# A change to a kernel

A Trainium2 kernel in raw Bass. Each change is traced through the code before it is run; then its result is given, and at the end why.

## The inputs

From the reference program:

~~~python
kernel_name = 'mk_conv_attn_hybrid_d2_conv_nchw512_r2_a7524b'
~~~

The reference program's inputs, by name, type and shape:

~~~text
x: float32 [2, 256, 32, 32]
L0_conv_norm_w: float32 [256]
L0_conv_norm_b: float32 [256]
L0_conv_wq: float32 [256, 256]
L0_conv_bq: float32 [256]
L0_conv_wk: float32 [256, 256]
L0_conv_bk: float32 [256]
L0_conv_wv: float32 [256, 256]
L0_conv_bv: float32 [256]
L0_conv_wp: float32 [256, 256]
L0_conv_bp: float32 [256]
L1_attn_Wq: float32 [256, 256]
L1_attn_bq: float32 [256]
L1_attn_Wk: float32 [256, 256]
L1_attn_bk: float32 [256]
L1_attn_Wv: float32 [256, 256]
L1_attn_bv: float32 [256]
L1_attn_Wo: float32 [256, 256]
L1_attn_bo: float32 [256]
L1_ffn_Wg: float32 [256, 8]
L1_ffn_bg: float32 [8]
L1_ffn_W1: float32 [8, 256, 384]
L1_ffn_b1: float32 [8, 384]
L1_ffn_W2: float32 [8, 384, 256]
L1_ffn_b2: float32 [8, 256]
~~~

## The kernel

This version passes the check below. Parts that the changes do not touch are left out, as marked.

~~~python
from contextlib import ExitStack
import numpy as np
import concourse.bass as bass
from concourse import mybir
ALU = mybir.AluOpType
ACT = mybir.ActivationFunctionType
AX_X = mybir.AxisListType.X
F32 = mybir.dt.float32
F16 = mybir.dt.float16
U32 = mybir.dt.uint32
U8 = mybir.dt.uint8
P = 128
B = 2
C = 256
CC = C // P
N = 1024
NT = N // P
HALF = N // 2
QUARTER = N // 4
HEADS = 8
BH = B * HEADS
# ... lines 22 to 28 left out
TT = T // P
TILES = 2 * TT + E - 1
# ... lines 31 to 39 left out
def dft_constants():
    k = np.arange(P)
    def rows(freq, length, last):
# ... lines 43 to 51 left out
    o0, io0 = rows(1 + 2 * k, HALF, False)
    o1, io1 = rows(1 + 2 * (k + P), HALF, False)
    e, ie = rows(2 + 4 * k, QUARTER, False)
    z, iz = rows(4 * k, QUARTER, True)
# ... lines 56 to 84 left out
def conv_attn_moe_kernel(nc, g, out):
    with ExitStack() as ctx:
        def sb(name, shape, dt=F32):
            return ctx.enter_context(nc.sbuf_tensor(name, shape, dt))
        def sem(name):
            return ctx.enter_context(nc.semaphore(name))
# ... lines 91 to 98 left out
        ps = ctx.enter_context(nc.psum_tensor("ps", [P, 8, 512], F32))
        psS = ps[:, 0:2, :].rearrange("p a n -> p (a n)")
        psV = ps[:, 2:6, :].rearrange("p a n -> p (a n)").rearrange("p (j c) -> p j c", c=C)
# ... lines 102 to 106 left out
        ident, blockdiag = const[:, 0:P], const[:, P:2 * P]
# ... lines 108 to 166 left out
        CROSS_PARTS = (((0, 2), (2, 4)), ((0, 2), (2, 3), (3, 4)))
# ... lines 168 to 222 left out
        def bank(f):
            return ps[:, bank_of(f), :]
# ... lines 225 to 228 left out
        filled, v_taken, a_taken, high_made = sem("filled"), sem("v_taken"), sem("a_taken"), sem("high_made")
        sums_full, sums_taken = sem("sums_full"), sem("sums_taken")
# ... lines 231 to 234 left out
        s_full, s_exp = sem("s_full"), sem("s_exp")
        x_in = [sem(f"x_in{q}") for q in range(B * CC)]
        w_in, aw_in, small_in, late_in, const_in, fwd_in = sem("w_in"), sem("aw_in"), sem("small_in"), sem("late_in"), sem("const_in"), sem("fwd_in")
        inv32_in = sem("inv32_in")
        rows_ready, mean_ready, spread_ready, affine_ready = sem("rows_ready"), sem("mean_ready"), sem("spread_ready"), sem("affine_ready")
        h32_ready, h0_high, h0_low, h1_high, h1_low = sem("h32_ready"), sem("h0_high"), sem("h0_low"), sem("h1_high"), sem("h1_low")
        bias_ready, p_high, p_low, u_ready = sem("bias_ready"), sem("p_high"), sem("p_low"), sem("u_ready")
        var_ready, rstd_ready, xf32_ready, xf_high, xf_ready = (sem(n) for n in ("var_ready", "rstd_ready", "xf32_ready", "xf_high", "xf_ready"))
        spec_ready, peak_ready, exp_ready, weight_ready = (sem(n) for n in ("spec_ready", "peak_ready", "exp_ready", "weight_ready"))
        y_ready, cx_half = [sem(f"y_ready{b}") for b in range(B)], sem("cx_half")
        shift_ready = sem("shift_ready")
        yn_ready, biased = sem("yn_ready"), sem("biased")
        even_ready = sem("even_ready")
        crossed = sem("crossed")
        v_step = sem("v_step")
        root_ready = sem("root_ready")
        out_sem = sem("out_sem")
        consts_made = sem("consts_made")
        ACTV = nc.scalar.activation
        V, PL, PE = nc.vector, nc.gpsimd, nc.tensor
# ... lines 255 to 259 left out
        before, all_ones = (const16[:, k * P:(k + 1) * P] for k in range(2))
# ... lines 261 to 280 left out
        gt = small_b[:, P:P + 4 * TT].rearrange("p (k j) -> p k j", k=4)
        cum = small_b[:, P + 4 * TT:P + 4 * TT + 4 * E].rearrange("p (k e) -> p k e", k=4)
        rt = view(work, 0, [5, TT * E], F32)
        oh = view(work, 3, [3, TT * E], F16)
        oh32 = view(work, 4, [2, TT * E], F32)
        slot = view(work, 5, [3, 2 * TT], F32)
        slot16 = view(work, 5.375, [2, 2 * TT], F16)
        slot_u = view(work, 5.5, [3, 2 * TT], F32).bitcast(U32)
        onehot_p = view(tiles, 8, [P, 2 * TT], F16)
        hot = view(tiles, 5, [TILES, 2 * TT], F16)
        onehot_t = view(tiles, 0, [TILES, 2 * TT], F16)
        pf, at_row = view(work, 6, [5, TILES], F32), view(work, 7.75, [3, TILES], F32)
        idx = sb("idx", [P, 2, TILES], U32)
        ended = view(work, 7, [TILES * E], F16)
        gx = view(late, 0, [6, C], F32)
        hf = view(late, 6, [3, HC * P], F32)
        xT = view(late, 11, [2, 2, CC * P], F16)
        ysb = view(late, 17, [4, C], F32)
        psx = [ps[:, 0, 0:CC * P], ps[:, 1, 0:CC * P]]
        psh = [ps[:, 2, 0:HC * P], ps[:, 3, 0:HC * P]]
        psy = [ps[:, 4, 0:C], ps[:, 5, 0:C]]
        ygot = [view(tiles, 0, [TT, C], F32), view(work, 0, [TT, C], F32)]
        outT = view(l0, 32, [B * CC, N], F32)
        tt = t1.rearrange("p b j c -> p (b j) c")
        wg_in, ffn_in, b1_in, b2_in = sem("wg_in"), sem("ffn_in"), sem("b1_in"), sem("b2_in")
        stage_in, we_high, we_low = [sem(f"stage_in{i}") for i in range(3)], sem("we_high"), sem("we_low")
        w2_in, row_out = sem("w2_in"), sem("row_out")
        gate_ready, gexp_ready, choice_ready, perm_part, idx_ready, where_ready = (
            sem(n) for n in ("gate_ready", "gexp_ready", "choice_ready", "perm_part", "idx_ready", "where_ready"))
        gates_ready = sem("gates_ready")
        OUT_PAIRS = ((0, 1), (2, 3), (4, 5), (6,), (7,))
        hot_weighed = sem("hot_weighed")
        gathered = [sem(f"gathered{k}") for k in range(6)]
        scattered = [sem(f"scattered{k}") for k in range(4)]
# ... lines 315 to 321 stand in the diff
            return ps[:, n, :].rearrange("p (k t) -> p k t", k=CC)
        block = ctx.enter_context(nc.Block())
        @block.sync
        def _(sp):
            for b in range(B):
                for k in range(CC):
                    sp.dma_start(x_sb[b][:, k, :], g["x"][b].rearrange("(k p) a b -> k p (a b)", p=P)[k]).then_inc(x_in[b * CC + k], 16)
                if b == 0:
                    sp.dma_start(const[:, :], g["const_f32"]).then_inc(const_in, 16)
                    for n, name in enumerate(["L0_conv_norm_w", "L0_conv_norm_b", "L0_conv_bq", "L0_conv_bk", "L0_conv_bv"]):
                        sp.dma_start(cols[:, n, :], g[name].rearrange("(k p) -> p k", p=P), allow_slow_non_contiguous=True).then_inc(small_in, 16)
            for i, name in enumerate(["fwd_hi", "fwd_lo"]):
                sp.dma_start(fwd[i][:, :], g[name]).then_inc(fwd_in, 16)
            sp.dma_start(wg_sb[:, :, :], g["L1_ffn_Wg"].rearrange("(k p) e -> p k e", p=P)).then_inc(wg_in, 16)
            sp.dma_start(inv32[:, :], g["inv_f32"]).then_inc(inv32_in, 16)
            sp.wait_ge(sums_full, B * NT)
            for e in range(E):
                sp.dma_start(b1_sb[:, E - 1 - e, :], g["L1_ffn_b1"][e].rearrange("(k p) -> p k", p=P), allow_slow_non_contiguous=True).then_inc(b1_in, 16)
            def first_load(e):
                if e >= 3:
                    sp.wait_ge(we_low, e - 2)
                sp.dma_start(stage[e % 3].rearrange("p (k h) -> p k h", k=CC),
                             g["L1_ffn_W1"][e].rearrange("(k p) h -> p k h", p=P)).then_inc(stage_in[e % 3], 16)
            def second_load(e):
                sp.dma_start(experts[:, E - 1 - e, CC * H:].rearrange("p (k h) -> p k h", k=HC),
                             g["L1_ffn_W2"][e].rearrange("(k p) h -> p k h", p=P)).then_inc(w2_in, 16)
            for e in range(3):
                first_load(e)
            for e in range(4):
                second_load(e)
            sp.wait_ge(u_ready, B * NT)
            sp.dma_start(const16, g["const_f16"]).then_inc(ffn_in, 16)
            sp.dma_start(route_f32, g["route_f32"]).then_inc(ffn_in, 16)
            for e in range(3, 8):
                first_load(e)
            for e in range(4, 8):
                second_load(e)
            sp.wait_ge(spec_ready, B)
            for e in range(E):
                sp.dma_start(b2_all[:, E - 1 - e, :], g["L1_ffn_b2"][e].partition_broadcast(P)).then_inc(b2_in, 16)
            wait_taken(sp, FIRST["I1"] + 3)
            sp.dma_start(numbers, g["numbers_f16"]).then_inc(ffn_in, 16)
            for b in range(B):
                sp.wait_ge(yn_ready, b + 1)
                sp.dma_start(xrows.rearrange("(p j) c -> p j c", p=P)[:, b * NT:(b + 1) * NT, :], yn[b][:, :, :]).then_inc(row_out, 16)
            for c in range(2):
                for k in range(4):
                    sp.wait_ge(scattered[k], 16 * len(range(k, TILES - 1 + c, 4)))
                for q in range(8):
                    sp.dma_start(ygot[c][:, 2 * q:2 * q + 2, :],
# ... lines 372 to 380 stand in the diff
        def _(pool):
            PL.memset(half_neg[:, :], -0.5).then_inc(consts_made, 1)
            PL.memset(mean_of_all[:, :], 1.0 / C).then_inc(consts_made, 1)
            pool.dma_start(bp_all[:, :], g["L0_conv_bp"].partition_broadcast(P)).then_inc(late_in, 16)
            pool.dma_start(bo_all[:, :], g["L1_attn_bo"].partition_broadcast(P)).then_inc(late_in, 16)
            pool.dma_start(bg_all[:, :], g["L1_ffn_bg"].partition_broadcast(P)).then_inc(late_in, 16)
            for n, name in enumerate(["bq", "bk", "bv"]):
                pool.dma_start(qkv_row[:, n * C:(n + 1) * C], g[f"L1_attn_{name}"].rearrange("(a n) -> a n", a=1)).then_inc(late_in, 16)
            pool.wait_ge(consts_made, 2)
            def group_root(b):
                wait_taken(pool, fills(f"gn{b}")[1])
                PL.tensor_tensor(gn[:, 3, b * CC:(b + 1) * CC], gn[:, 5, b * CC:(b + 1) * CC], half_neg[:, 0:CC], ALU.pow).then_inc(root_ready, 1)
            group_root(0)
            pool.wait_ge(h0_high, 1)
            PL.tensor_tensor(h[0][1][:, 0, :], h32[:, 0, :], h[0][0][:, 0, :], ALU.subtract).then_inc(h0_low, 1)
            def rstd(n, b, js=slice(0, NT)):
                pool.wait_ge(var_ready, n + 1)
                PL.tensor_tensor(trs[b][:, 1, js], trs[b][:, 0, js], half_neg[:, js], ALU.pow).then_inc(rstd_ready, 1)
            for n in range(B * NT):
                if n in (4, 5):
                    k = n - 4
                    pool.wait_ge(h1_high, k + 1)
                    PL.tensor_tensor(h[1][1][:, k, :], h32[:, k, :], h[1][0][:, k, :], ALU.subtract).then_inc(h1_low, 1)
                for half in range(2):
                    s = slice(half * HALF, (half + 1) * HALF)
                    pool.wait_ge(p_high, 2 * n + half + 1)
                    if n >= 2:
                        pool.wait_ge(sums_full, n - 1)
                    PL.tensor_tensor(Pt[1][:, n % 2, s], prob[:, n % 2, s], Pt[0][:, n % 2, s], ALU.subtract).then_inc(p_low, 1)
                if n == 1:
                    group_root(1)
                if n == 9:
                    rstd(0, 0)
            def cross_products(b):
                for first, last in CROSS_PARTS[b]:
                    wait_taken(pool, fills(f"Q{b}")[4 * last - 2])
                    a = slice(first, last)
# ... lines 418 to 423 left out
            rstd(3, 1, slice(0, NT // 2))
            rstd(4, 1, slice(NT // 2, NT))
            pool.wait_ge(row_out, 16 * B)
            pool.wait_ge(idx_ready, 1)
            for i in range(TILES + 7):
# ... lines 429 to 435 left out
                if s >= 0:
                    pool.wait_ge(y_taken, s + 1)
                    pool.indirect_dma_start(yrows, bass.IndirectOffsetOnAxis(idx[:, 1, s:s + 1], 0), ysb[:, s % 4, :], None).then_inc(scattered[s % 4], 16)
        @block.scalar
        def _(act):
# ... lines 441 to 446 left out
            def make_high(f, dst, src, **kw):
                act.wait_ge(filled, f + 1)
                ACTV(dst, src, ACT.Identity, **kw).then_inc(high_made, 1)
            def take(f, dst, src, **kw):
                act.wait_ge(filled, f + 1)
                ACTV(dst, src, ACT.Identity, **kw).then_inc(a_taken, 1)
# ... lines 453 to 455 left out
            def normalise(b):
# ... lines 457 to 459 left out
                for k in range(CC):
                    q = b * CC + k
                    ACTV(h32[:, k, :], x_sb[b][:, k, :], ACT.Identity, bias=gn[:, 7, q:q + 1],
                         scale=gn[:, 6, q:q + 1]).then_inc(h32_ready, 1)
# ... lines 464 to 472 left out
            def xf_hi(b):
                for i, part in enumerate((slice(0, 4), slice(4, 8))):
                    act.wait_ge(xf32_ready, 2 * b + i + 1)
                    ACTV(xf[0][:, part, :], xf32[b][:, part, :], ACT.Identity).then_inc(xf_high, 1)
# ... lines 477 to 483 left out
            def delays():
                act.wait_ge(peak_ready, 1)
                ACTV(dspace[2][0:BH, :], dspace[0][0:BH, :], ACT.Exp, bias=top[:, 16:17], scale=1.0 / (N * DK)).then_inc(exp_ready, 1)
            def first_high(e):
# ... lines 488 to 490 left out
                ACTV(first_16[:, E - 1 - e, 0:CC * H], stage[e % 3], ACT.Identity).then_inc(we_high, 1)
            def even_copies(b):
                if b:
                    act.wait_ge(y_ready[b], 2)
                for m in range(CC):
                    f = fills(f"I{b}")[m]
                    act.wait_ge(filled, f + 1)
                    ACTV(ehalf[b][:, m, 0:QUARTER], bank(f)[:, QUARTER:512], ACT.Identity).then_inc(even_ready, 1)
            def normal_rows(b):
                act.wait_ge(shift_ready, b + 1)
                for j in range(NT):
                    if b and j == NT // 2:
                        act.wait_ge(shift_ready, b + 2)
                    last = ACTV(yn[b][:, j, :], t1[:, b, j, :], ACT.Identity, bias=trs[b][:, 2, j:j + 1], scale=trs[b][:, 1, j:j + 1])
# ... lines 505 to 511 left out
            make_high(f, A[0].rearrange("p k c -> p (k c)"), bank(f), scale=ATT_SCALE)
# ... lines 513 to 516 left out
            for n in range(B * NT):
# ... lines 518 to 530 left out
                for half in range(2):
                    s = slice(half * HALF, (half + 1) * HALF)
                    ACTV(prob[:, n % 2, s], psS[:, s], ACT.Exp, bias=sm[:, 2, n:n + 1], accum_out=part[:, half, n:n + 1]).then_inc(s_exp, 1)
                if n >= 2:
                    act.wait_ge(sums_full, n - 1)
                for half in range(2):
                    s = slice(half * HALF, (half + 1) * HALF)
                    act.wait_ge(s_exp, 2 * n + half + 1)
                    ACTV(Pt[0][:, n % 2, s], prob[:, n % 2, s], ACT.Identity).then_inc(p_high, 1)
                if n == 2:
                    normalise(1)
                if n in (3, 4):
                    act.wait_ge(h32_ready, CC + n - 2)
                    ACTV(h[1][0][:, n - 3, :], h32[:, n - 3, :], ACT.Identity).then_inc(h1_high, 1)
# ... lines 545 to 555 left out
            first_high(3)
            take_qkv(1, range(5, 7))
            first_high(4)
            take_qkv(1, range(7, NT))
            turned_tokens(1)
            for e in range(5, E):
                first_high(e)
            delays()
            even_copies(0)
            even_copies(1)
            normal_rows(0)
            normal_rows(1)
            act.wait_ge(gate_ready, 1)
            ACTV(gt[:, 1, :], gt[:, 0, :], ACT.Exp).then_inc(gexp_ready, 1)
            ACTV(part[:, 0, 0:1], half_neg[:, 0:1], ACT.Gelu)
            act.wait_ge(b1_in, 16 * E)
            act.wait_ge(where_ready, 1)
            for i in range(TILES + 1):
                if i < TILES:
                    act.wait_ge(x_turned, i + 1)
                    if i >= 2:
                        act.wait_ge(hid_full, i - 1)
                    ACTV(xT[:, i % 2, 0, :], psx[i % 2], ACT.Identity).then_inc(x_high_made, 1)
                s = i - 1
                if s < 0:
                    continue
                expert = act.value_load(where[0:1, s:s + 1], min_val=0, max_val=E - 1)
                act.wait_ge(hid_full, s + 1)
                if s >= 3:
                    act.wait_ge(y_full, s - 2)
                for m in range(HC):
                    last = ACTV(hf[:, s % 3, m * P:(m + 1) * P], psh[s % 2][:, m * P:(m + 1) * P], ACT.Gelu,
# ... lines 588 to 596 stand in the diff
            def step(ins):
                steps[0] += 1
                ins.then_inc(v_step, 1)
                dve.wait_ge(v_step, steps[0])
            def full(f):
                dve.wait_ge(filled, f + 1)
            def low(f, dst, src, hi, scalar=1.0, op0=ALU.mult):
                full(f)
                dve.wait_ge(high_made, high_count(f))
                V.scalar_tensor_tensor(out=dst, in0=src, scalar=scalar, in1=hi, op0=op0, op1=ALU.subtract).then_inc(v_taken, 1)
            V.memset(ones[:, :], 1.0)
            step(V.memset(dc_row[:, :], 0.0))
            V.memset(dc_row[:, 0:1], float(N)).then_inc(rows_ready, 1)
            def channel_stats(b):
                for q in range(b * CC, (b + 1) * CC):
                    dve.wait_ge(x_in[q], 16)
                    for s in range(2):
                        last = V.bn_stats(bn[:, q, s, :], x_sb[b][:, q % CC, s * 512:(s + 1) * 512])
                    step(last)
                    last = V.bn_aggr(mv[:, q, :], bn[:, q, :, :].rearrange("p a b -> p (a b)"))
                last.then_inc(mean_ready, 1)
            def group_mean(b):
                q = slice(b * CC, (b + 1) * CC)
                f = fills(f"gn{b}")[0]
                full(f)
                V.tensor_copy(gn[:, 1, q], bank(f)[:, 0:CC]).then_inc(v_taken, 1)
                wait_taken(dve, f)
                step(V.tensor_tensor(gn[:, 2, q], mv[:, q, 0], gn[:, 1, q], ALU.subtract))
                step(V.tensor_tensor(gn[:, 4, q], gn[:, 2, q], gn[:, 2, q], ALU.mult))
                V.tensor_tensor(gn[:, 4, q], gn[:, 4, q], mv[:, q, 1], ALU.add).then_inc(spread_ready, 1)
            def group_affine(b):
                q = slice(b * CC, (b + 1) * CC)
# ... lines 629 to 671 left out
            def z_low(b, m, halves=range(2)):
                for half in halves:
                    f = FIRST[f"G{b}_{m}"] + half
                    s = slice(half * 512, (half + 1) * 512)
# ... lines 676 to 720 left out
            def token_shift(n, b, js=slice(0, NT)):
# ... lines 722 to 734 left out
            def xf_low(b):
                for i, part in enumerate((slice(0, 4), slice(4, 8))):
                    dve.wait_ge(xf_high, 2 * b + i + 1)
                    V.tensor_tensor(xf[1][:, part, :], xf32[b][:, part, :], xf[0][:, part, :], ALU.subtract).then_inc(xf_ready, 1)
            def x_low(b, m, parts=range(2)):
                for k in parts:
                    f = FIRST[f"D{b}_{m}"] + k
                    s = slice(k * 512, (k + 1) * 512)
                    low(f, xhat[1][:, m, s], bank(f), xhat[0][:, m, s])
            def cross_spectrum(b, parts):
                for part in parts:
                    first, last = CROSS_PARTS[b][part]
                    made = 2 * (len(CROSS_PARTS[0]) * b + part)
                    wait_taken(dve, fills(f"Q{b}")[4 * last - 2])
                    a, ah = slice(first, last), slice(first * HEADS, last * HEADS)
# ... lines 750 to 771 left out
            def delays():
                hs = slice(0, BH)
# ... lines 774 to 796 left out
                V.tensor_scalar(by_sum[:, :], ident[hs, hs], top[:, 18:19], None, ALU.mult).then_inc(weight_ready, 1)
# ... lines 798 to 818 left out
            def add_out_bias(b, parts=range(2)):
                for part in (slice(4 * i, 4 * i + 4) for i in parts):
                    V.tensor_tensor(t1[:, b, part, :], t1[:, b, part, :], bo_all[:, :].unsqueeze(1).to_broadcast([P, 4, C]), ALU.add).then_inc(biased, 1)
            def delay_weights():
# ... lines 823 to 826 left out
                pairs = wh_raw[:, :].rearrange("p (a i x) -> p a i x", i=2, x=BH)
                w = [wh[:, n, :].rearrange("p (a x) -> p a x", x=BH) for n in range(4)]
                V.tensor_tensor(w[2], pair_mask, pairs[:, :, 0, :], ALU.mult)
                step(V.tensor_tensor(w[0], pair_mask, pairs[:, :, 1, :], ALU.mult))
                step(V.tensor_tensor(w[1], pairs[:, :, 1, :], w[0], ALU.subtract))
                step(V.tensor_tensor(w[3], w[2], w[1], ALU.add))
            def apply_delays(b, halves=(1, 0)):
                xs = slice(b * HEADS, (b + 1) * HEADS)
# ... lines 835 to 840 left out
                for half in halves:
                    a = slice(2 * half, 2 * half + 2)
# ... lines 843 to 860 left out
            def inverse_odd(b):
                for m in range(CC):
# ... lines 863 to 865 left out
                    first = V.tensor_tensor(cx32[b][:, m, 0:HALF], ee, bank(f), ALU.add)
                    if m == 1:
                        first.then_inc(cx_half, 1)
# ... lines 869 to 897 left out
            ALL, FRONT, BACK = slice(0, NT), slice(0, NT // 2), slice(NT // 2, NT)
# ... lines 899 to 919 left out
            def route():
                chosen, count, upto, off, prods = (rt[:, k, :] for k in range(5))
                step(V.tensor_copy(chosen, gidx[:, :, :].rearrange("p j e -> p (j e)")))
                V.tensor_tensor(gt[:, 0, :], mx[:, :, 1], mx[:, :, 0], ALU.subtract).then_inc(gate_ready, 1)
# ... lines 924 to 962 left out
                step(V.scalar_tensor_tensor(out=pf[:, 0, :], in0=bank(f)[:, 0:TILES], scalar=-1.0, in1=pf[:, 1, :], op0=ALU.add, op1=ALU.add))
                V.tensor_scalar(idx[:, 0, :], pf[:, 0, :], 0.0, None, ALU.max).then_inc(idx_ready, 1)
                after = ended[0:1, :].rearrange("p (s e) -> p s e", e=E)
                step(V.tensor_tensor(after, iota_tile[0:1, :].unsqueeze(2).to_broadcast([1, TILES, E]),
                                     cum[0:1, 1, :].unsqueeze(1).to_broadcast([1, TILES, E]), ALU.is_ge))
                step(V.tensor_reduce(at_row[0:1, 0, :], after, AX_X, ALU.add))
                step(V.tensor_scalar(at_row[0:1, 1, :], at_row[0:1, 0, :], -1.0, float(E - 1), ALU.mult, ALU.add))
                step(V.tensor_scalar(at_row[0:1, 2, :], at_row[0:1, 1, :], 0.0, None, ALU.max))
                V.tensor_copy(where[:, 0:TILES], at_row[0:1, 2, :]).then_inc(where_ready, 1)
                V.tensor_scalar(pf[:, 2, :], pf[:, 1, :], 0.0, float(T), ALU.is_gt, ALU.mult)
                step(V.scalar_tensor_tensor(out=pf[:, 3, :], in0=pf[:, 0, :], scalar=0.0, in1=spare_row, op0=ALU.is_lt, op1=ALU.mult))
                step(V.tensor_tensor(pf[:, 4, :], pf[:, 0, :], pf[:, 2, :], ALU.add))
                V.tensor_tensor(idx[:, 1, :], pf[:, 4, :], pf[:, 3, :], ALU.add).then_inc(idx_ready, 1)
                dve.wait_ge(gexp_ready, 1)
                swapped, kept, own, total, share = (count[:, k * TT:(k + 1) * TT] for k in range(5))
                V.tensor_scalar(total, gt[:, 1, :], 1.0, None, ALU.add)
                step(V.tensor_tensor(swapped, by_tile(chosen)[:, :, 0], by_tile(chosen)[:, :, 1], ALU.is_gt))
                V.reciprocal(share, total)
                V.tensor_tensor(own, gt[:, 1, :], swapped, ALU.mult)
                step(V.tensor_scalar(kept, swapped, -1.0, 1.0, ALU.mult, ALU.add))
                V.tensor_tensor(own, own, kept, ALU.add)
                step(V.tensor_tensor(gt[:, 0, :], gt[:, 1, :], kept, ALU.mult))
                step(V.tensor_tensor(gt[:, 0, :], gt[:, 0, :], swapped, ALU.add))
                V.tensor_tensor(gt[:, 2, :], own, share, ALU.mult)
                V.tensor_tensor(gt[:, 3, :], gt[:, 0, :], share, ALU.mult).then_inc(gates_ready, 1)
                dve.wait_ge(gates_ready, 1)
            def take_gathered(s):
                dve.wait_ge(x_high_made, s + 1)
                V.tensor_tensor(xT[:, s % 2, 1, :], psx[s % 2], xT[:, s % 2, 0, :], ALU.subtract).then_inc(x_taken, 1)
            def take_result(s):
                e = dve.value_load(where[0:1, s:s + 1], min_val=0, max_val=E - 1)
                dve.wait_ge(y_full, s + 1)
# ... lines 995 to 1013 stand in the diff
            z_low(0, 1)
            for n in range(B * NT + 1):
                if n >= 1:
                    weigh_values(n - 1)
                if n in (6, 7):
                    z_low(1, n - 6, range(1))
                if n in (14, 15):
                    x_low(0, n - 14, range(1))
                if n < B * NT:
                    score_max(n)
                if n == 0:
                    channel_stats(1)
                if n == 1:
                    group_mean(1)
                if n == 2:
                    group_affine(1)
                if n in ATTN_STEPS:
                    attn_weight_low(ATTN_STEPS.index(n))
                if n in (6, 7):
                    z_low(1, n - 6, range(1, 2))
                if n in (14, 15):
                    x_low(0, n - 14, range(1, 2))
                if n == NT:
                    dve.wait_ge(late_in, 16 * 6)
                    take_tokens(0)
                if n == 9:
                    token_stats(0)
                if n == 10:
                    token_norm(0)
                if n in (11, 12):
                    fold_tokens(0, (n - 11,))
                if n == 11:
# ... lines 1046 to 1063 left out
            cross_spectrum(1, (0,))
            cross_spectrum(1, (1,))
            for e in range(2, 4):
                first_low(e)
            cross_spectrum(1, (2,))
            delays()
            gate_take(0, (1,))
            gate_take(1, (0,))
            w_fold()
            for e in range(6, E):
                first_low(e)
            delay_weights()
            apply_delays(0)
            gate_take(1, (1,))
            apply_delays(1, (1,))
            inverse_even(0)
            apply_delays(1, (0,))
            inverse_odd(0)
            inverse_even(1)
            inverse_odd(1)
            add_attention(0)
            spread(0, ALL)
            add_attention(1)
            spread(1, BACK)
            token_shift(3, 1, FRONT)
            gate_order(1, FRONT)
            token_shift(4, 1, BACK)
            gate_order(1, BACK)
            route()
            dve.wait_ge(b2_in, 16 * E)
            for i in range(TILES + RESULT_LAG):
                if i < TILES:
# ... lines 1096 to 1102 stand in the diff
            def fill(name):
                f = at[0]
                at[0] += 1
                assert RING[f][2] == name
                if PHASE2 + 2 <= f < PHASE2 + 4:
                    pe.wait_ge(s_exp, 2 * B * NT)
                elif PHASE2 + 4 <= f < PHASE2 + 8:
                    pe.wait_ge(sums_taken, (NT // 2) * B)
                elif before_in_bank(f) is not None:
                    wait_taken(pe, before_in_bank(f))
                return bank(f)
            def product(dst, parts, more=()):
                seq = []
                for (lh, ll), (rh, rl) in parts:
                    seq += [(lh, rh), (lh, rl), (ll, rh)]
                seq += list(more)
                for n, (lhs, rhs) in enumerate(seq):
                    last = PE.matmul(dst, lhs, rhs, start=(n == 0), stop=(n == len(seq) - 1))
                return last
            def keep_busy(dst, n):
                for _ in range(n):
                    PE.matmul(dst, qkvW[0][:, 0, 0:P], qkvW[0][:, 0, 0:512], start=True, stop=True)
            def hl(pair, *ix):
                return tuple(t[ix] for t in pair)
            S = slice(None)
            def group_means(b):
                pe.wait_ge(mean_ready, b + 1)
                PE.matmul(fill(f"gn{b}")[:, 0:CC], blockdiag, mv[:, b * CC:(b + 1) * CC, 0], start=True, stop=True).then_inc(filled, 1)
            def group_spreads(b):
                pe.wait_ge(spread_ready, b + 1)
                PE.matmul(fill(f"gn{b}")[:, 0:CC], blockdiag, gn[:, 4, b * CC:(b + 1) * CC], start=True, stop=True).then_inc(filled, 1)
            def attn_weight(w):
# ... lines 1135 to 1137 left out
                for m in range(CC):
                    for o in range(CC):
                        last = PE.transpose(dst[:, m * C + o * P:m * C + (o + 1) * P], raw(4 + w, o)[:, m * P:(m + 1) * P], ident)
# ... lines 1141 to 1145 left out
            for m in range(CC):
                for o in range(CC):
                    last = PE.transpose(dst[:, m * C + o * P:m * C + (o + 1) * P], raw(WP, o)[:, m * P:(m + 1) * P], ident)
# ... lines 1149 to 1151 left out
            for m in range(CC):
                for o in range(CC):
                    last = PE.matmul(dst[:, m * C:(m + 1) * C], raw(WQ, o)[:, m * P:(m + 1) * P], raw(WK, o), start=(o == 0), stop=(o == CC - 1))
# ... lines 1155 to 1158 left out
            for col, w, c in ((0, WK, BQ), (2, WQ, BK)):
                for m in range(CC):
                    for o in range(CC):
                        PE.matmul(dst[:, col + m:col + m + 1], raw(w, o)[:, m * P:(m + 1) * P], cols[:, c, o:o + 1], start=(o == 0), stop=(o == CC - 1))
            for o in range(CC):
                PE.matmul(dst[0:1, 4:5], cols[:, BQ, o:o + 1], cols[:, BK, o:o + 1], start=(o == 0), stop=(o == CC - 1))
            for o in range(CC):
                last = PE.matmul(dst[0:1, 8:8 + C], cols[:, BV, o:o + 1], wpT[:, o, :], start=(o == 0), stop=(o == CC - 1))
            last.then_inc(filled, 1)
            def project_queries(b, m, halves=range(2)):
# ... lines 1169 to 1171 left out
                for half in halves:
                    s = slice(half * 512, (half + 1) * 512)
                    product(fill(f"G{b}_{m}"), [(hl(A, S, k, slice(m * P, (m + 1) * P)), hl(h[b], S, k, s)) for k in range(CC)]).then_inc(filled, 1)
            def project_values(n):
# ... lines 1176 to 1179 left out
                product(fill(f"U{n}")[:, 0:C + 1], [(hl(h[b], S, k, slice(i * P, (i + 1) * P)), hl(UW, S, k, S)) for k in range(CC)],
                        [(ones[:, :], t[:, 0:C + 1]) for t in ub]).then_inc(filled, 1)
            def scores(n):
# ... lines 1183 to 1185 left out
                for half in range(2):
                    if n >= 1:
                        pe.wait_ge(s_exp, 2 * n - 1 + half)
                    product(psS[:, half * 512:(half + 1) * 512],
                            [(hl(z[b], S, k, slice(i * P, (i + 1) * P)), hl(h[b], S, k, slice(half * 512, (half + 1) * 512))) for k in range(CC)]).then_inc(s_full, 1)
            def residual(b):
# ... lines 1192 to 1195 left out
                for j in range(NT):
                    for k in range(CC):
                        PE.matmul(psV[:, j, k * P:(k + 1) * P], x_sb[b][:, k, j * P:(j + 1) * P], ident, is_transpose=True,
                                  start=(j % 2 == 0 and k == 0), stop=False, skip_group_check=True)
            def sum_values(n):
                b, i = n // NT, n % NT
                pe.wait_ge(u_ready, n + 1)
                for j in range(NT):
                    if j % (NT // 2) == 0:
                        pe.wait_ge(p_low, 2 * n + 1 + 2 * j // NT)
                    for l, r in ((0, 0), (0, 1), (1, 0)):
                        last = PE.matmul(psV[:, j, :], Pt[l][:, n % 2, j * P:(j + 1) * P], u[r][:, n % 2, :],
                                         start=False, stop=(i == NT - 1), skip_group_check=True)
# ... lines 1209 to 1212 left out
            def odd_spectrum(b, m):
                pe.wait_ge(fwd_in, 32)
                pe.wait_ge(xf_ready, 2 * b + 1)
                cs_ = slice(m * P, (m + 1) * P)
                product(fill(f"D{b}_{m}"), [(hl(xf, S, k, cs_), tuple(odd(t, k) for t in fwd)) for k in range(4)]).then_inc(filled, 1)
            def even_spectra(b, m):
                cs_ = slice(m * P, (m + 1) * P)
# ... lines 1220 to 1225 left out
            def project(b):
                pe.wait_ge(late_in, 16 * 6)
                wait_taken(pe, FIRST[f"D{b}_1"] + 1)
                for j in range(NT):
                    for lo, n in ((0, 512), (512, 256)):
                        more = [(dc_row[:, :], qkv_row[:, lo:lo + n])] if j == 6 else []
                        product(fill(f"Q{b}")[:, 0:n], [(hl(xhat, S, k, slice(j * P, (j + 1) * P)), hl(qkvW, S, k, slice(lo, lo + n))) for k in range(CC)],
                                more).then_inc(filled, 1)
            def correlate():
# ... lines 1235 to 1238 left out
                keep_busy(dst, 6)
                pe.wait_ge(spec_ready, B)
                for which in range(2):
                    for k in range(2):
                        last = PE.matmul(dst[0:BH, which * QUARTER:(which + 1) * QUARTER], sp_(4 + 2 * which + k),
# ... lines 1244 to 1246 left out
                for k in range(4):
                    last = PE.matmul(dst[0:BH, :], sp_(k), odd(inv32, k), start=(k == 0), stop=(k == 3))
                last.then_inc(filled, 1)
            def weight_spectrum():
                dst = fill("T")
                keep_busy(dst, 7)
                pe.wait_ge(weight_ready, 1)
                for j in range(NT):
                    last = PE.matmul(dst[:, j * BH:(j + 1) * BH], dspace[1][0:BH, j * P:(j + 1) * P], by_sum[:, :], start=True, stop=True)
                last.then_inc(filled, 1)
                dst = fill("W")
                keep_busy(dst, 6)
                wait_taken(pe, FIRST["T"])
                for j in range(NT):
                    if j < 4:
                        ks = [(k, tuple(odd(t, k)[:, j * P:(j + 1) * P] for t in fwd)) for k in range(4)]
                    else:
                        which = (j - 4) // 2
                        ks = [(4 + 2 * which + k, tuple(even(t, which, k)[:, (j % 2) * P:(j % 2 + 1) * P] for t in fwd)) for k in range(2)]
                    last = product(dst[:, j * BH:(j + 1) * BH],
                                   [(tab, hl(wT, S, slice(k * BH, (k + 1) * BH))) for k, tab in ks])
                last.then_inc(filled, 1)
            def inverse(b):
                for m in range(CC):
                    dst = fill(f"I{b}")
                    if m == 0:
                        keep_busy(dst, 0 if b else 10)
                    pe.wait_ge(y_ready[b], 1)
                    for which in range(2):
                        for k in range(2):
                            last = PE.matmul(dst[:, which * QUARTER:(which + 1) * QUARTER], Y32[b][:, 4 + 2 * which + k, m * P:(m + 1) * P],
                                             even(inv32, which, k), start=(k == 0), stop=(k == 1))
                    last.then_inc(filled, 1)
                for m in range(CC):
                    dst = fill(f"I{b}")
                    pe.wait_ge(y_ready[b], 2)
                    for k in range(4):
                        last = PE.matmul(dst, Y32[b][:, k, m * P:(m + 1) * P], odd(inv32, k), start=(k == 0), stop=(k == 3))
                    last.then_inc(filled, 1)
            def out_project(b):
                for j in range(NT):
# ... lines 1288 to 1293 left out
                    for k in range(CC):
                        last = PE.matmul(dst, cx32[b][:, k, j * P:(j + 1) * P], woW[:, k, :], start=(k == 0), stop=(k == CC - 1))
                    last.then_inc(filled, 1)
            def turn_tokens(b, k):
                dst = fill(f"YT{b}")
                pe.wait_ge(biased, 2 * b + k // 2 + 1)
                for m in range(CC):
                    for a in range(2):
                        last = PE.transpose(dst[:, m * 2 * P + a * P:m * 2 * P + (a + 1) * P], t1[:, b, 2 * k + a, m * P:(m + 1) * P], ident)
                last.then_inc(filled, 1)
            def gate(b, half):
# ... lines 1305 to 1307 left out
                for j in range(NT // 2):
                    at_token = (half * NT // 2 + j) * P
                    for k in range(CC):
                        last = PE.matmul(dst[:, j * E:(j + 1) * E], tT[b][:, k, at_token:at_token + P], wg_sb[:, k, :],
                                         start=(k == 0), stop=(k == CC - 1))
                last.then_inc(filled, 1)
            def gate_means():
# ... lines 1315 to 1317 left out
                for k in range(CC):
                    last = PE.matmul(dst[:, 0:E], mean_of_all[:, :], wg_sb[:, k, :], start=(k == 0), stop=(k == CC - 1))
                last.then_inc(filled, 1)
            def gate_columns():
                wait_taken(pe, FIRST["wgm"])
                dst = fill("woWg")
                for m in range(CC):
                    for o in range(CC):
                        last = PE.matmul(dst[:, m * E:(m + 1) * E], raw(7, o)[:, m * P:(m + 1) * P], wg_sb[:, o, :], start=(o == 0), stop=(o == CC - 1))
                last.then_inc(filled, 1)
            def turn_gathered(s):
# ... lines 1329 to 1331 left out
                for k in range(CC):
                    last = PE.transpose(psx[s % 2][:, k * P:(k + 1) * P], gx[:, s % 6, k * P:(k + 1) * P], ident)
# ... lines 1334 to 1348 left out
            def hidden(s):
# ... lines 1350 to 1352 left out
                for m in range(HC):
                    for n, (l, r, k) in enumerate([(l, r, k) for k in range(CC) for l, r in ((0, 0), (0, 1), (1, 0))]):
                        last = PE.matmul(psh[s % 2][:, m * P:(m + 1) * P], weight_in(s, l, k, m), xT[:, s % 2, r, k * P:(k + 1) * P],
# ... lines 1356 to 1359 left out
            def results(s):
                pe.wait_ge(gelu_done, s + 1)
                if s >= 2:
                    pe.wait_ge(y_taken, s - 1)
                for m in range(HC):
                    last = PE.matmul(psy[s % 2], hf[:, s % 3, m * P:(m + 1) * P], weight_out(s, m), start=(m == 0), stop=(m == HC - 1))
# ... lines 1366 to 1369 left out
            def read_where(i):
                n = min(8, TILES - i)
                _, at_expert[i % 16:i % 16 + n] = nc.values_load_multi_w_load_instructions(
                    where[0:1, i:i + n], engines=(mybir.EngineType.PE,), min_val=0, max_val=E - 1,
                    skip_runtime_bounds_check_because="VectorE holds them between 0 and E - 1")
            dst = fill("UW")
            for m in range(CC):
                for o in range(CC):
                    last = PE.matmul(dst[:, m * C:(m + 1) * C], raw(WV, o)[:, m * P:(m + 1) * P], wpT[:, o, :], start=(o == 0), stop=(o == CC - 1))
# ... lines 1379 to 1429 left out
            keep_busy(dst, 14)
            pe.wait_ge(choice_ready, 1)
            PE.matmul(dst[:, 0:TT * E], before, oh[:, 2, :], start=True, stop=True)
            PE.matmul(dst[:, TT * E:2 * TT * E], all_ones, oh[:, 2, :], start=True, stop=True).then_inc(filled, 1)
            dst = fill("perm")
            keep_busy(dst, 24)
            for q in range(2 * TT):
                if q == 0:
                    pe.wait_ge(hot_weighed, 1)
                if q % 8 == 0:
                    pe.wait_ge(perm_part, q // 8 + 1)
                c, j = q // TT, q % TT
                last = PE.matmul(dst[:, c * TILES:(c + 1) * TILES], onehot_p[:, :, q], onehot_t[:, :, q], start=(j == 0), stop=(j == TT - 1))
            last.then_inc(filled, 1)
            spare_bank = 6 if bank_of(FIRST["perm"]) == 7 else 7
            wait_taken(pe, max(f for f in range(len(RING)) if bank_of(f) == spare_bank))
            keep_busy(ps[:, spare_bank, :], 16)
            pe.wait_ge(idx_ready, 1)
            pe.wait_ge(where_ready, 1)
            pe.wait_ge(we_low, E)
            pe.wait_ge(w2_in, 16 * E)
            read_where(0)
            for i in range(TILES + RESULT_LAG):
                if i < TILES:
                    turn_gathered(i)
                first = hidden(i - 1) if 0 <= i - 1 < TILES else iter(())
                second = results(i - RESULT_LAG) if 0 <= i - RESULT_LAG < TILES else iter(())
                for n in range(3 * HC):
                    next(first, None)
                    next(first, None)
                    if n % 3 == 1:
                        next(second, None)
                    if n == 2 and 0 < i < TILES and i % 8 == 0:
                        read_where(i)
                    if n == 4 and i < TILES:
                        hidden_addresses(i)
                    if n == 6 and 0 <= i + 1 - RESULT_LAG < TILES:
                        result_addresses(i + 1 - RESULT_LAG)
                for _ in first:
# ... lines 1469 to 1485 stand in the diff
        'L1_ffn_W1', 'L1_ffn_b1', 'L1_ffn_W2', 'L1_ffn_b2']
def kernel(**inputs):
    import numpy as _np
    import concourse.bacc as _bacc
    from concourse import mybir as _mybir
    from concourse.bass_utils import run_bass_kernel_spmd as _run
    nc = _bacc.Bacc("TRN2", target_bir_lowering=False, num_devices=1)
    arrays, tensors = {}, {}
    given = {name: _np.ascontiguousarray(inputs[name]) for name in _INS}
    for name, a in {**given, **dft_constants()}.items():
        arrays[f"in_{name}_dram"] = a
        tensors[name] = nc.dram_tensor(f"in_{name}_dram", a.shape, _mybir.dt.from_np(a.dtype), kind="ExternalInput").ap()
    out = nc.dram_tensor("out_0_dram", (B, C, 32, 32), _mybir.dt.float32, kind="ExternalOutput").ap()
    conv_attn_moe_kernel(nc, tensors, out)
    r = _run(nc, [arrays], core_ids=[0])
    return r.results[0]["out_0_dram"]
~~~

## The check

Each version is built for the chip and then run in the instruction-level simulator with its race detector on. The run must end, and the outputs must be finite and agree with the reference within bounds. A version can fail by a data race, a semaphore race, a deadlock, NaN or inf, wrong values, a read of memory that it has not written, or a refusal by the build. The simulator fills memory that was never written with NaN and refuses most reads of bytes that still belong to an earlier tile. The race detector takes semaphore waits and drains, with what follows from them, as order. Queue order serves between TensorE's matmuls and transposes, except in the row-tile case below; on another engine it does not order a compute instruction's write after an earlier compute instruction's read, whatever the distance. It also counts as data races, when nothing orders them, two engines on one PSUM bank and 32-partition quadrant, reads included; two matmuls from different row tiles of one tiling mode into one bank and quadrant; and two Pool instructions in which different Q7 cores both read or both write the same 16 partitions, the cores being counted from each operand's start partition. A wait on an engine's compute instruction covers its earlier compute instructions. Most reads of SBUF or PSUM bytes last written under another tensor's name are refused, padding included.

## Change 1, to the kernel above

~~~diff
--- before.py
+++ after.py
@@ -315,7 +315,8 @@
         x_turned, x_high_made, x_taken, hid_full, gelu_done, y_full, y_taken = (
             sem(n) for n in ("x_turned", "x_high_made", "x_taken", "hid_full", "gelu_done", "y_full", "y_taken"))
         y_in = [[sem(f"y{c + 1}_in{q}") for q in range(8)] for c in range(2)]
-        combined, out_turned, out_taken, last_taken = sem("combined"), sem("out_turned"), sem("out_taken"), sem("last_taken")
+        weighed, out_turned = [sem(f"weighed{c}") for c in range(2)], sem("out_turned")
+        out_taken = [sem(f"out_taken_{e}") for e in ("a", "v")]
         def out_part(q):
             return outT[:, (q // 4) * CC:(q // 4 + 1) * CC, (q % 4) * 2 * P:(q % 4 + 1) * 2 * P]
         def out_bank(n):
@@ -372,9 +373,8 @@
                                  yrows[c * T:(c + 1) * T, :].rearrange("(p j) c -> p j c", p=P)[:, 2 * q:2 * q + 2, :]).then_inc(y_in[c][q], 16)
             for pairs in OUT_PAIRS:
                 b, of = pairs[0] // 4, slice(pairs[0] % 4 * 2 * P, (pairs[-1] % 4 + 1) * 2 * P)
-                sp.wait_ge(out_taken, 1 + pairs[-1])
-                if pairs[-1] == 7:
-                    sp.wait_ge(last_taken, 1)
+                sp.wait_ge(out_taken[0], pairs[-1] // 2 + 1 + pairs[-1] // 7)
+                sp.wait_ge(out_taken[1], (pairs[-1] + 1) // 2)
                 sp.dma_start(out[b].rearrange("(k p) a b -> p k (a b)", p=P)[:, :, of], outT[:, b * CC:(b + 1) * CC, of]).then_inc(out_sem, 16)
             sp.wait_ge(out_sem, 16 * len(OUT_PAIRS))
         @block.gpsimd
@@ -588,9 +588,14 @@
                                 bias=b1_sb[:, bass.ds(expert, 1), m])
                 last.then_inc(gelu_done, 1)
             for q in range(8):
+                act.wait_ge(y_in[0][q], 16)
+                for j in (2 * q, 2 * q + 1):
+                    last = ACTV(ygot[0][:, j, :], ygot[0][:, j, :], ACT.Identity, scale=gt[:, 2, j:j + 1])
+                last.then_inc(weighed[0], 1)
+            for q in (0, 2, 4, 6, 7):
                 act.wait_ge(out_turned, q + 1)
                 ks = slice(0, 1 if q == 7 else CC)
-                ACTV(out_part(q)[:, ks, :], out_bank(q)[:, ks, :], ACT.Identity).then_inc(out_taken, 1)
+                ACTV(out_part(q)[:, ks, :], out_bank(q)[:, ks, :], ACT.Identity).then_inc(out_taken[0], 1)
         @block.vector
         def _(dve):
             steps = [0]
@@ -995,19 +1000,19 @@
                 if s >= 4:
                     dve.wait_ge(scattered[s % 4], 16 * (s // 4))
                 V.tensor_tensor(ysb[:, s % 4, :], psy[s % 2], b2_all[:, bass.ds(e, 1), :].rearrange("p a c -> p (a c)"), ALU.add).then_inc(y_taken, 1)
-            def combine():
-                for c in range(2):
-                    for q in range(8):
-                        dve.wait_ge(y_in[c][q], 16)
-                        for j in (2 * q, 2 * q + 1):
-                            last = V.scalar_tensor_tensor(out=tt[:, j, :], in0=ygot[c][:, j, :], scalar=gt[:, 2 + c, j:j + 1],
-                                                          in1=tt[:, j, :], op0=ALU.mult, op1=ALU.add)
-                            if c == 1:
-                                last.then_inc(combined, 1)
-                    if c == 0:
-                        step(last)
-                dve.wait_ge(out_turned, 9)
-                V.tensor_copy(out_part(7)[:, 1, :], out_bank(0)[:, 1, :]).then_inc(last_taken, 1)
+            def weigh_second():
+                for q in range(8):
+                    dve.wait_ge(y_in[1][q], 16)
+                    for j in (2 * q, 2 * q + 1):
+                        last = V.tensor_scalar(ygot[1][:, j, :], ygot[1][:, j, :], gt[:, 3, j:j + 1], None, ALU.mult)
+                    last.then_inc(weighed[1], 1)
+                    if q in (3, 5, 7):
+                        take_out(q - 2)
+                take_out(7)
+            def take_out(q):
+                dve.wait_ge(out_turned, q + 1)
+                ks = slice(1 if q == 7 else 0, CC)
+                V.tensor_copy(out_part(q)[:, ks, :], out_bank(q)[:, ks, :]).then_inc(out_taken[1], 1)
             f = FIRST["UW"]
             low(f, UW[1][:, :, 0:C], bank(f).rearrange("p (k c) -> p k c", k=CC), UW[0][:, :, 0:C])
             z_low(0, 0)
@@ -1096,7 +1101,7 @@
                     take_gathered(i)
                 if 0 <= i - RESULT_LAG < TILES:
                     take_result(i - RESULT_LAG)
-            combine()
+            weigh_second()
         @block.tensor
         def _(pe):
             at = [0]
@@ -1469,17 +1474,26 @@
                     pass
                 for _ in second:
                     pass
+            def turn_rows(q, rows, first, end):
+                for a in range(2):
+                    for m in range(CC):
+                        last = PE.matmul(ps[:, q, m * 2 * P + a * P:m * 2 * P + (a + 1) * P], rows[:, 2 * q + a, m * P:(m + 1) * P], ident,
+                                         is_transpose=True, start=(first and a == 0 and m == 0), stop=end, skip_group_check=True)
+                return last
+            pe.wait_ge(y_taken, TILES)
+            for q in range(7):
+                turn_rows(q, tt, True, False)
+            keep_busy(ps[:, 7, :], 12)
+            for q in range(7):
+                pe.wait_ge(weighed[0], q + 1)
+                turn_rows(q, ygot[0], False, False)
+                keep_busy(ps[:, 7, :], 1)
+            turn_rows(7, tt, True, False)
+            pe.wait_ge(weighed[0], 8)
+            turn_rows(7, ygot[0], False, False)
             for q in range(8):
-                for a in range(2):
-                    pe.wait_ge(combined, 2 * q + a + 1)
-                    for m in range(CC):
-                        apart = m == 1 and q == 7
-                        if apart and a == 0:
-                            pe.wait_ge(out_taken, 1)
-                        last = PE.transpose(ps[:, 0 if apart else q, m * 2 * P + a * P:m * 2 * P + (a + 1) * P], tt[:, 2 * q + a, m * P:(m + 1) * P], ident)
-                        if a == 1 and m == 0 and q == 7:
-                            last.then_inc(out_turned, 1)
-                last.then_inc(out_turned, 1)
+                pe.wait_ge(weighed[1], q + 1)
+                turn_rows(q, ygot[1], False, True).then_inc(out_turned, 1)
 _INS = ['x', 'L0_conv_norm_w', 'L0_conv_norm_b', 'L0_conv_wq', 'L0_conv_bq', 'L0_conv_wk', 'L0_conv_bk',
         'L0_conv_wv', 'L0_conv_bv', 'L0_conv_wp', 'L0_conv_bp', 'L1_attn_Wq', 'L1_attn_bq', 'L1_attn_Wk',
         'L1_attn_bk', 'L1_attn_Wv', 'L1_attn_bv', 'L1_attn_Wo', 'L1_attn_bo', 'L1_ffn_Wg', 'L1_ffn_bg',
~~~

### Trace

1. The hunks, in order.
- Hunk 1: drops `combined`, `last_taken`; adds `weighed[0..1]`; `out_taken` becomes a pair (ScalarE, VectorE).
- Hunk 2: each output DMA waits on both `out_taken` counters.
- Hunk 3: ScalarE scales `ygot[0]` in place by `gt[:, 2]`, increments `weighed[0]`, and copies banks 0, 2, 4, 6, 7 to `outT`.
- Hunk 4: `combine` becomes `weigh_second` (scales `ygot[1]` by `gt[:, 3]`) with `take_out`, which copies banks 1, 3, 5, 7.
- Hunk 5: the call is renamed.
- Hunk 6: TensorE sums three transposes (`tt`, `ygot[0]`, `ygot[1]`) in bank q, with `keep_busy` into bank 7.

2. Counts. ScalarE increments `weighed[0]` 8 times and VectorE `weighed[1]` 8 times; TensorE waits for at most 8 of each. `out_turned` gets 8 increments, and the highest wait is q + 1 = 8. `out_taken[0]` counts q = 0, 2, 4, 6, 7 as 1 to 5; `out_taken[1]` counts q = 1, 3, 5, 7 as 1 to 4. The sync waits, `pairs[-1] // 2 + 1 + pairs[-1] // 7` and `(pairs[-1] + 1) // 2`:
- (0, 1): 1 and 1, covering q 0 and q 1.
- (2, 3): 2 and 2.
- (4, 5): 3 and 3.
- (6,): 4 and 3; q 6 is ScalarE's fourth.
- (7,): 5 and 4, both halves of q 7.
Each semaphore has one incrementing engine, so each value names one instruction.

3. Can the engines wait in a ring? VectorE at q = 3 has raised `weighed[1]` to 4 and then waits `out_turned >= 2`. TensorE needs `weighed[0] >= 8` and `weighed[1] >= 2` for that. ScalarE raises `weighed[0]` to 8 before its first `out_turned` wait and needs only `y_in[0][q]`. At q = 5 the wait is 4, at q = 7 it is 6, and the final `take_out(7)` waits for 8 with `weighed[1]` at 8. Every wait is reachable.

4. Is ScalarE's read of `gt[:, 2]` ordered after VectorE's write? ScalarE has no wait on `gates_ready`. The chain: VectorE writes `gt[:, 2, :]`, then `gt[:, 3, :]` with `.then_inc(gates_ready, 1)`, then `dve.wait_ge(gates_ready, 1)`, which covers the earlier write. `y_taken` increments follow that wait. The scatter waits `y_taken >= s + 1`, the sync queue waits `scattered[k]` before loading `ygot`, and ScalarE waits `y_in[0][q] >= 16`. The read is ordered through that chain.

5. In-place scaling. `ygot[0]` rows 2q, 2q+1 are written by one DMA with its own semaphore `y_in[0][q]`, scaled by ScalarE, then read by TensorE after `weighed[0] >= q + 1`, which sits on the second row's instruction and covers the first. `ygot[1]` follows the same pattern with `weighed[1]`. The two instructions of a pair touch different rows, so neither depends on the other. A [128, 1] fp32 pointer is legal as `scale` and as the `tensor_scalar` operand, and the reads are under the names the DMA wrote.

6. Early PSUM writes. TensorE now starts at `pe.wait_ge(y_taken, TILES)` instead of at `combined`. Banks 4, 5 (`psy`): the last VectorE read carries `y_taken` = TILES. Banks 0, 1 (`psx`): VectorE's `take_gathered` reads come earlier on VectorE and are covered by that wait. ScalarE's copies are covered because VectorE waited `x_high_made`. Banks 2, 3 (`psh`): `results(s)` waits `gelu_done >= s + 1` up to TILES. Banks 6, 7: the spare one is covered by `wait_taken(pe, max(...))`. The other one, like the `perm` bank, was read by VectorE before `idx_ready`, and TensorE waits `idx_ready >= 1`. No earlier reader is left unordered in the printed lines.

7. `tt` is now read by TensorE without `combined`. Its last VectorE writes precede `route()`, so the wait on `y_taken` covers them. Bodies such as `add_attention` are left out.

8. Accumulation. In bank q the first matmul (a = 0, m = 0) has `start=True`. The Trainium skill, "PSUM — Partial Sum Buffer", states that such a matmul clears the written-bits of the whole bank on the quadrants it writes, and that a later matmul without the flag overwrites where the bit is clear and adds where it is set. It also notes that an fp32 transpose sets the bits, while 1- or 2-byte transposes never accumulate. The four `tt` transposes cover columns 0:128, 256:384, 128:256 and 384:512, disjoint, so each overwrites. The `ygot` operands are F32 views, and those transposes add. `keep_busy` writes only bank 7, and its last call (q = 6) precedes `turn_rows(7, tt, True, False)`, which clears the bits again. All are full-array TensorE instructions, so queue order serves. The sum is `tt + g2·y0 + g3·y1`, as before. Whether the simulator adds a transposing matmul with `start=False` onto set bits is not fixed by the printed lines beyond the page's note. `residual` only has transposes overwriting and plain matmuls adding.

9. Readers against TensorE. ScalarE reads bank q after `out_turned >= q + 1`, attached to the last matmul into that bank. Later matmuls go to higher banks. VectorE's reads of banks 1, 3, 5 are the same case. For q up to 6 each bank has exactly one reading engine: even banks ScalarE, odd banks VectorE.

10. Bank 7: can two engines read it at once? ScalarE runs `act.wait_ge(out_turned, 8)` and reads `out_bank(7)[:, 0:1, :]`, columns 0:256 of `ps[:, 7, :]`, all 128 partitions. VectorE's `take_out(7)` runs `dve.wait_ge(out_turned, 8)` and reads `out_bank(7)[:, 1:2, :]`, columns 256:512 of the same bank, all 128 partitions. ScalarE never waits on `out_taken[1]` and VectorE never waits on `out_taken[0]`. Only the sync queue waits on them, afterwards. Both reads are released by the same increment, and no semaphore path joins them. The passing code kept them apart: `ps[:, 0 if apart else q, ...]` put the m = 1 half of q 7 in bank 0, and VectorE read `out_bank(0)[:, 1, :]`. That placement is removed. The same PSUM page states that ScalarE and VectorE reads of one bank and quadrant collide even at disjoint columns, and the check counts two engines on one bank and quadrant as a data race, reads included. All four quadrants of bank 7 are shared.

11. `outT` writes. ScalarE and VectorE write disjoint parts: different q, or k = 0 against k = 1 for q 7. The output DMAs wait for both, as counted in step 2. What `view(l0, 32, ...)` overlays is left out. The copies still come after `y_in`, so they are no earlier in the chain than before.

12. Weighing. The operands are legal and four semaphores replace four less one (`combined`, `out_taken`, `last_taken` out; two `weighed` and two `out_taken` in), so a build refusal is unlikely. No deadlock and no ambiguous wait was found. The open point of step 8 could at most give wrong values, which are judged only at the end of the run. The unordered pair of reads on bank 7 in step 10 exists on every schedule and is met during the run. The forecast is a data race, a PSUM bank conflict between ScalarE and VectorE on bank 7.

Verdict before the run: it fails with a data race (chance of passing: 4 in 100).

### Result

The version failed with a data race.

~~~text
PsumBankConflict: PSUM bank conflict (core 0): Activation READ(ps) and the earlier DVE READ(ps) both use PSUM bank 7, partitions 0-31, and nothing orders them: the earlier instruction is DVE instruction #628 and engine Activation is only synchronized with DVE instructions through #626.
Prior Instruction I-4242 : DVE TensorCopy wait:S[out_turned]>=8 out=[dt.float32@l0_set+12032:[[12288, 128], [1, 256]]] in=[dt.float32@ps_set+3840:[[4096, 128], [1, 256]]]  update:S[out_taken_v]++1
Current Instruction I-2388 : ACT Activation wait:S[out_turned]>=8 out=[dt.float32@l0_set+11008:[[12288, 128], [1, 256]]] in=[dt.float32@ps_set+3584:[[4096, 128], [1, 256]], 0, 1, 0] func=ActivationFunctionType.Identity  update:S[out_taken_a]++1
~~~

## Trying a fix

Step 10 found it: DVE I-4242 (`ps_set+3840`) and Activation I-2388 (`ps_set+3584`) read bank 7, both released by `out_turned` >= 8. One read must follow the other; waiting for ScalarE's fifth `out_taken[0]` in `take_out(7)` keeps the new placement. Other banks have one reader.

~~~diff
--- before.py
+++ after.py
@@ -1012,4 +1012,6 @@
             def take_out(q):
                 dve.wait_ge(out_turned, q + 1)
+                if q == 7:
+                    dve.wait_ge(out_taken[0], 5)
                 ks = slice(1 if q == 7 else 0, CC)
                 V.tensor_copy(out_part(q)[:, ks, :], out_bank(q)[:, ks, :]).then_inc(out_taken[1], 1)
~~~

Only ScalarE increments `out_taken[0]`, and the fifth increment sits on its bank 7 copy, so VectorE's read now follows that read. ScalarE needs only `out_turned` >= 8 for it, which TensorE reaches after `weighed[1]` is 8, so no ring arises. The sync counts stay. The remaining risk is wrong values: the sums rest on fp32 transposes with `start=False` adding in PSUM, which step 8 left open. Passing is likelier than not. Chance of passing: 82 in 100.

The patched version passed the check.

The pass confirms that the added wait orders the two bank 7 reads; it was not run on a chip. The patch cures the fault and gives up only the overlap of the two half-bank copies, while the weighing and accumulating transposes stay. "Other banks have one reader" holds for the final copies; earlier, ScalarE and VectorE both read `psx`, ordered by `x_high_made`.

## Why change 1 failed

The check's rule decides: two engines on one PSUM bank and quadrant need an order, reads included, and an increment that releases both gives none. Before the change the halves of q = 7 lay in banks 7 and 0. A chip can meet the fault too: the Trainium skill, "PSUM — Partial Sum Buffer", reports that such reads, where they overlap in time, raise `PSUM_COLLISION` and mostly return wrong data.

The trace in hindsight. Step 10 decided it, with the right pair, bank and columns. Step 8's remark on `residual` is borne out by the printed matmul lines of `residual` and `sum_values`. Its doubt is settled for the simulator only: the patched version keeps the accumulating `turn_rows` transposes and passes. Steps 7 and 11 leaned on left-out code (`add_attention`, the overlay of `view`), and the patched version keeps those accesses. The trace named no second fault, and none showed.

To carry over. When a change moves matmul outputs between PSUM banks or divides the evacuation between ScalarE and VectorE, list the engines that read or write each bank. Two engines on one bank and quadrant conflict, even at disjoint columns, unless one access is ordered after the other; an increment that releases both does not order them, and a further wait, as in the patch, does.
